# A change to a kernel

A Trainium2 kernel in raw Bass. Each change is traced through the code before it is run; then its result is given, and at the end why.

## The inputs

The reference program's inputs, by name, type and shape:

~~~text
L0_attn_h_t: float32 [1, 2048, 128]
L0_attn_W_DQ: float32 [128, 32]
L0_attn_b_DQ: float32 [32]
L0_attn_W_UQ: float32 [32, 1024]
L0_attn_b_UQ: float32 [1024]
L0_attn_W_DKV: float32 [128, 32]
L0_attn_b_DKV: float32 [32]
L0_attn_W_UK: float32 [32, 1024]
L0_attn_b_UK: float32 [1024]
L0_attn_W_UV: float32 [32, 1024]
L0_attn_b_UV: float32 [1024]
L0_attn_W_QR: float32 [32, 256]
L0_attn_b_QR: float32 [256]
L0_attn_W_KR: float32 [128, 32]
L0_attn_b_KR: float32 [32]
L0_attn_W_O: float32 [1024, 128]
L0_attn_b_O: float32 [128]
L0_ffn_gate_w: float32 [8, 128]
L0_ffn_down_w: float32 [8, 64, 128]
L0_ffn_down_b: float32 [8, 64]
L0_ffn_up_w: float32 [8, 128, 64]
L0_ffn_up_b: float32 [8, 128]
L1_attn_W_emb: float32 [2048, 128]
L1_attn_W_anchor: float32 [64, 64]
L1_attn_W_out: float32 [128, 1024]
L1_attn_b_out: float32 [128]
L1_ffn_w_gate: float32 [128, 8]
L1_ffn_w_g: float32 [8, 128, 176]
L1_ffn_w_u: float32 [8, 128, 176]
L1_ffn_w_d: float32 [8, 176, 128]
~~~

## The kernel

This version passes the check below. Parts that the changes do not touch are left out, as marked.

~~~python
from contextlib import ExitStack
import concourse.bass as bass
from concourse import mybir
ALU = mybir.AluOpType
ACT = mybir.ActivationFunctionType
AX = mybir.AxisListType
F32 = mybir.dt.float32
F32R = mybir.dt.float32r
U32 = mybir.dt.uint32
P = 128
BLK = 512
TPB = BLK // P
EPS = 1e-5
def build_kernel(nc, d, out):
    S, D = d["L0_attn_h_t"].shape[1:]
    NT = S // P
    NB = S // BLK
    C = d["L0_attn_W_DQ"].shape[1]
# ... lines 19 to 25 left out
    with ctx:
        def sb(name, shape, dt=F32):
            return ctx.enter_context(nc.sbuf_tensor(name, shape, dt))
        def sem(name):
            return ctx.enter_context(nc.semaphore(name))
        ps = ctx.enter_context(nc.psum_tensor("ps", [P, 8, BLK], F32))
        X = sb("X", [P, NT, D])
        ident = sb("ident", [P, P])
        ones_row = sb("ones_row", [1, P])
        mhalf = sb("mhalf", [P, TPB])
        E = d["L0_ffn_gate_w"].shape[0]
        BN = d["L0_ffn_down_w"].shape[1]
# ... lines 38 to 40 left out
        M1 = d["L1_ffn_w_g"].shape[2]
# ... lines 42 to 49 left out
        half_eye = sb("half_eye", [P, BN])
        iota8 = sb("iota8", [P, E])
# ... lines 52 to 58 left out
        g_bias = sb("g_bias", [P, D])
        spread = sb("spread", [P, E, M1], F32R)
# ... lines 61 to 70 left out
        hT = sb("hT", [P, NB, BLK])
        hn = sb("hn", [P, NT, D])
        prep = ExitStack()
        def sb(name, shape, dt=F32, stack=prep):
            return stack.enter_context(nc.sbuf_tensor(name, shape, dt))
        spread_f = sb("spread_f", [P, E, M1])
# ... lines 77 to 92 left out
        def sb(name, shape, dt=F32):
            return ctx.enter_context(nc.sbuf_tensor(name, shape, dt))
        anchors2 = sb("anchors2", [P, P])
# ... lines 96 to 118 left out
        def sb(name, shape, dt=F32, stack=attn):
            return stack.enter_context(nc.sbuf_tensor(name, shape, dt))
# ... lines 121 to 129 left out
        key = sb("key", [P, KBUF, S], F32R)
        q_rows = sb("q_rows", [P, NB, BLK], F32R)
        q_cols = sb("q_cols", [P, NB, BLK], F32R)
# ... lines 133 to 144 stand in the diff
        s_wT_ps, s_wT, s_place = sem("s_wT_ps"), sem("s_wT"), sem("s_place")
        s_a_ps, s_wah, s_wal, s_kb_ps, s_kb = sem("s_a_ps"), sem("s_wah"), sem("s_wal"), sem("s_kb_ps"), sem("s_kb")
        s_bias, s_bkm = sem("s_bias"), sem("s_bkm")
        s_kk_ps, s_cq_ps, s_val_ps = sem("s_kk_ps"), sem("s_cq_ps"), sem("s_val_ps")
        s_kkh, s_cqh, s_kk, s_cq, s_val, s_qcol = (sem(n) for n in ("s_kkh", "s_cqh", "s_kk", "s_cq", "s_val", "s_qcol"))
        s_g_ps, s_g, s_b_ps, s_gb, s_gbias = sem("s_g_ps"), sem("s_g"), sem("s_b_ps"), sem("s_gb"), sem("s_gbias")
        RING = NT
        CPB = NT // 2
        NBLK = H * NB
        NCHUNK = NBLK * CPB
        NG = P // C
        NW = NT // (2 * NG)
        VSUM = (2, 3)
        ADDS = NT - NG - len(VSUM)
# ... lines 159 to 165 stand in the diff
        den_sb = sb("den_sb", [P, BLK])
        den = sb("den", [P, 2, NG, TPB])
        mx = sb("mx", [P, 2, TPB, 4])
        u_sb = sb("u_sb", [P, 2, BLK])
        dsum = sb("dsum", [P, 2, TPB])
        rden = sb("rden", [P, 2, TPB])
        s_aside = sem("s_aside")
        s_kps, s_kh, s_key = sem("s_kps"), sem("s_kh"), sem("s_key")
        s_mps, s_mrd, s_sel = sem("s_mps"), sem("s_mrd"), sem("s_nmx")
        s_shift = sem("s_shift")
# ... lines 176 to 181 stand in the diff
        turn = 0
        for x in range(2 * LEAD):
            place_item(("rows", x), 3 + x % 4)
        for n in range(NBLK):
            todo = []
            for slot in range(CPB):
                lin = CPB * n + slot + LEAD
                if lin < NCHUNK:
                    todo += [("rows", 2 * lin), ("rows", 2 * lin + 1)]
                if slot == 0 and n + KLEAD < NBLK:
# ... lines 192 to 210 stand in the diff
            return late.enter_context(nc.sbuf_tensor(name, shape, dt))
        hT_hi = sb("hT_hi", [P, S], F32R)
        hT_lo = sb("hT_lo", [P, S], F32R)
        w_hi = [sb(f"w_hi{n}", [P, E * M1], F32R) for n in range(3)]
        with ExitStack() as over:
            w_lo = [over.enter_context(nc.sbuf_tensor(f"w_lo{n}", [P, E * M1], F32R)) for n in range(3)]
        w_raw = [sb(f"w_raw{n}", [P, E * M1]) for n in range(3)]
        cen = emb[:, :, :].rearrange("p (b t) d -> p b (t d)", b=2).rearrange("p b (h a) -> p b h a", a=A)
        prb_hT = hT[:, :, :].rearrange("p (b x) n -> p b (x n)", b=2).rearrange("p b (h a) -> p b h a", a=A)
# ... lines 220 to 235 left out
        def layernorm(tag, wait_x, whole, by_scalar=NB, signals=None, first=0):
            names = ("st", "mv", "ve", "rstd", "hn", "ps", "hT", "lo") + (("nmr", "hns") if by_scalar < NB else ())
            s = signals or {n: sem(f"s_{tag}_{n}") for n in names}
# ... lines 239 to 266 left out
            def norm(eng, b):
# ... lines 268 to 295 left out
        s_an_ps, s_an, s_up_ps, s_upx, s_wo_ps, s_wo = (sem(n) for n in ("s_an_ps", "s_an", "s_up_ps", "s_upx", "s_wo_ps", "s_wo"))
        s_wa_ps, s_wa2, s_wa_lo, s_wv_ps, s_wv = sem("s_wa_ps"), sem("s_wa2"), sem("s_wa_lo"), sem("s_wv_ps"), sem("s_wv")
        s_sumd, s_pool_ps, s_pooled, s_lg, s_gv, s_ge, s_oh = (sem(n) for n in ("s_sumd", "s_pool_ps", "s_pooled", "s_lg", "s_gv", "s_ge", "s_oh"))
# ... lines 299 to 332 left out
        ln0, ln0_stats, ln0_pool, ln0_norm, ln0_pe, ln0_act, _, _ = layernorm("ln0", lambda dve, b: dve.wait_ge(s_acc, NBLK - NB + b + 1), True, NB,
                                                                                   ln_signals, NB)
        ln1, ln1_stats, ln1_pool, ln1_norm, ln1_pe, ln1_act, ln1_lo, ln1_normed = layernorm("ln1", lambda dve, b: dve.wait_ge(s_x2, b + 1), False, 1)
        with nc.Block() as block:
            @block.sync
            def _(sp):
# ... lines 339 to 373 left out
                sp.dma_start(b_out[:, :], d["L1_attn_b_out"].rearrange("(a n) -> a n", a=1).to_broadcast([P, D])).then_inc(ld_l1a, 16)
                def denominators(n):
                    sp.wait_ge(s_densb, n + 1)
                    if n >= 2:
                        sp.wait_ge(s_rden, 2 * (n - 1))
                    with nc.allow_non_contiguous_dma("4 x 128 x 4 words"):
                        for g in range(NG):
                            sp.dma_start(den[:, n % 2, g, :], den_sb[C * g:C * g + 1, :].rearrange("a (p i) -> a p i", i=TPB)).then_inc(s_dend, 16)
                for n in range(NBLK):
                    k = n % NB
                    if n >= 2:
                        denominators(n - 2)
# ... lines 386 to 388 left out
                    else:
                        sp.wait_ge(s_sc, NT * (n - NB + 1))
                    with nc.allow_non_contiguous_dma("128 x 4 words into one row"):
# ... lines 392 to 398 stand in the diff
                                 d[f"L1_ffn_{name}"].rearrange("e d m -> d e m")).then_inc(ld_l1f, 16)
                sp.dma_start(w_raw[2][:, :].rearrange("p (c n) -> p c n", c=CH),
                             d["L1_ffn_w_d"].rearrange("e m d -> (e m) d").rearrange("(c p) d -> p c d", p=P)).then_inc(ld_l1f, 16)
                out_v = out.rearrange("a (t p) d -> p (a t) d", p=P)
                for b in range(NB):
                    sp.wait_ge(s_x4, b + 1)
                    sp.dma_start(out_v[:, TPB * b:TPB * (b + 1), :], X[:, TPB * b:TPB * (b + 1), :]).then_inc(s_out, 16)
                sp.wait_ge(s_out, 16 * NB)
            @block.scalar
            def _(act):
# ... lines 409 to 445 left out
                def queries_hi(b, bank):
                    act.wait_ge(s_cq_ps, b + 1)
                    act.activation(q_rows[:, b, :], ps[:, bank, :], ACT.Identity, bias=unit[:, B_CQM:B_CQM + 1],
                                   scale=unit[:, M_CQ:M_CQ + 1]).then_inc(s_cqh, 1)
                def absorbed_hi(m):
                    act.wait_ge(s_a_ps, m + 1)
                    act.copy(wa_hi[:, 4 * m:4 * (m + 1), :], ps[:, A_BANK[m], :].rearrange("p (h c) -> p h c", h=4)).then_inc(s_wah, 1)
                def folded():
                    for m in range(2):
                        act.wait_ge(s_g_ps, m + 1)
                        act.copy(proj[:, 4 * m:4 * (m + 1), :], ps[:, BANK["folded", m], :].rearrange("p (h n) -> p h n", h=4)).then_inc(s_g, 1)
                def keys_hi(e, bank):
# ... lines 458 to 461 left out
                    act.activation(key[:, h % KBUF, b * BLK:(b + 1) * BLK], ps[:, bank, :], ACT.Identity, bias=kcol_m[:, h:h + 1],
                                   scale=unit[:, M_KEY:M_KEY + 1]).then_inc(s_kh, 1)
                def sums(n):
                    act.wait_ge(s_pv, NW * (n + 1))
                    if n >= 2:
                        act.wait_ge(s_ops, n - 1)
                    act.copy(u_sb[:, n % 2, :].rearrange("r (i p) -> r i p", i=TPB),
                             ps[:, U, :].rearrange("r (p i) -> r i p", i=TPB)).then_inc(s_usb, 1)
                def sums_out(n):
# ... lines 471 to 477 stand in the diff
                    if g >= RING and t == 0:
                        act.wait_ge(s_pv, NW * (n - 1) + 1)
                        act.wait_ge(s_sum, ADDS * (n - 1) + 6)
                    elif g >= RING and t == NT // 2:
                        act.wait_ge(s_pv, NW * n)
                        act.wait_ge(s_sum, ADDS * n)
                    act.activation(prob[:, g % RING, :], ps[:, g % 3, :], ACT.Exp, scale=SCALE).then_inc(s_exp, 1)
# ... lines 485 to 502 left out
                latents_hi(3, 2)
                keys_hi(2, U)
                keys_hi(3, 0)
# ... lines 506 to 517 stand in the diff
                            if n < 2:
                                queries_hi(n + 2, BANK["queries", n + 2])
                        if t == 12 and n == 0:
                            folded()
                        exponential(n, t)
# ... lines 523 to 530 stand in the diff
                act.activation(gate0T[:, :], ps[:, 0, AT_GATE:AT_GATE + E], ACT.Copy, scale=1.0 / S).then_inc(s_an, 1)
                act.wait_ge(s_up_ps, 1)
                act.copy(up_x[:, :, :], ps[:, 7, :].rearrange("p (j n) -> p j n", j=E // 2)).then_inc(s_upx, 1)
                ln0_act(act, 2, 3)
                def anchors_hi(m):
                    act.wait_ge(s_wa_ps, m + 1)
                    act.copy(w_a_hi[:, m * BLK:(m + 1) * BLK], ps[:, 7 - 2 * m, :]).then_inc(s_wa2, 1)
# ... lines 538 to 546 left out
                for m in range(2):
                    act.wait_ge(s_wo_ps, m + 1)
                    act.copy(w_oT[:, 4 * m:4 * (m + 1), :], ps[:, 1 + m, :].rearrange("p (h n) -> p h n", h=4)).then_inc(s_wo, 1)
# ... lines 550 to 556 left out
                act.copy(sel_dT[:, :], ps[:, 3, 0:P]).then_inc(s_sdT, 1)
# ... lines 558 to 648 left out
            def _(pool):
                done = [0]
                def step(ins):
                    ins.then_inc(s_const, 1)
                    done[0] += 1
                    pool.wait_ge(s_const, done[0])
# ... lines 655 to 662 left out
                def one_at(c, r):
                    step(pool.affine_select(out=unit[:, c:c + 1], in_=unit[:, c:c + 1], compare_op=ALU.not_equal, fill=1.0, base=-r,
                                            pattern=[[0, 1]], channel_multiplier=1))
                step(pool.memset(ident[:, :], 0.0))
                step(pool.affine_select(out=ident[:, :], in_=ident[:, :], compare_op=ALU.not_equal, fill=1.0, base=0,
                                        pattern=[[-1, P]], channel_multiplier=1))
                step(pool.memset(mhalf[:, :], -0.5))
                step(pool.memset(place[:, :], 0.0))
                for x in range(3):
                    step(pool.affine_select(out=place[:, x * C:(x + 1) * C], in_=place[:, x * C:(x + 1) * C], compare_op=ALU.not_equal,
                                            fill=1.0, base=0, pattern=[[-1, C]], channel_multiplier=1))
                pool.affine_select(out=place[:, ONE0:ONE1], in_=place[:, ONE0:ONE1], compare_op=ALU.not_equal, fill=1.0, base=-C,
                                   pattern=[[0, 2]], channel_multiplier=1).then_inc(s_place, 1)
# ... lines 676 to 684 left out
                step(pool.memset(unit[2 * C:3 * C, M_CQ:M_CQ + 1], 1.0))
                step(pool.memset(unit[2 * C:P, M_KK:M_KK + 1], 1.0))
# ... lines 687 to 689 left out
                pool.wait_ge(ld_p, 16 * N_LD_P)
                pool.tensor_tensor(b_kk[:, 1:2], b_kk[:, 0:1], unit[:, M_KK:M_KK + 1], ALU.mult).then_inc(s_bkm, 1)
                pool.tensor_tensor(unit[:, B_CQM:B_CQM + 1], unit[:, B_CQ:B_CQ + 1], unit[:, M_CQ:M_CQ + 1], ALU.mult).then_inc(s_bias, 1)
# ... lines 693 to 741 stand in the diff
                        done += 1
                        pool.wait_ge(s_sum, done)
                    for x in (2, 3):
                        pool.wait_ge(s_exp, NT * n + NG * g + x + 1)
# ... lines 746 to 760 stand in the diff
                pool.tensor_copy(gate1_hi[:, :], gate1[:, :]).then_inc(s_g1, 1)
                pool.wait_ge(s_g1, 1)
                pool.tensor_tensor(gate1_lo[:, :], gate1[:, :], gate1_hi[:, :].bitcast(F32), ALU.subtract).then_inc(s_g1, 1)
                pool.wait_ge(s_b0, 1)
                pool.wait_ge(ln0["hn"], 2 * NT)
                for b in range(NB):
                    xb = X[:, TPB * b:TPB * (b + 1), :]
                    pool.tensor_tensor(xb, xb, bias0[:, :].unsqueeze(1).to_broadcast([P, TPB, D]), ALU.add).then_inc(s_xb, 1)
# ... lines 769 to 771 left out
                for t in range(NT + 1):
                    if t < NT - 1:
# ... lines 774 to 776 left out
                        pool.tensor_tensor(phalf[t % 2], prb[t % 3][:, :, 0:A // 2], prb[t % 3][:, :, A // 2:A], ALU.add).then_inc(s_half, 1)
                    if t >= 1:
# ... lines 779 to 782 left out
                        pool.tensor_tensor(nrm[u % 3][:, :, :], prb[u % 3],
                                           trec[:, u % 2, :].unsqueeze(2).to_broadcast([P, H1, A]), ALU.mult).then_inc(s_nr, 1)
                        if 4 <= u < 4 + NB:
                            b = u - 4
                            xb = X[:, TPB * b:TPB * (b + 1), :]
# ... lines 788 to 803 left out
            def _(dve):
                def norm_stats(b):
                    dve.wait_ge(ld_x[b], 16)
                    for i in range(TPB):
                        dve.bn_stats(stats[:, b % 2, i, :], X[:, TPB * b + i, :]).then_inc(s_st, 1)
# ... lines 809 to 811 left out
                def norm(b):
# ... lines 813 to 816 left out
                def latents_lo(b, bank):
                    cols = slice(b * BLK, (b + 1) * BLK)
                    dve.wait_ge(s_kkh, b + 1)
                    dve.scalar_tensor_tensor(out=kk[:, cols], in0=ps[:, bank, :], scalar=b_kk[:, 0:1], in1=kk[:, cols].bitcast(F32),
                                             op0=ALU.add, op1=ALU.subtract).then_inc(s_kk, 1)
                def queries_lo(b, bank):
                    dve.wait_ge(s_cqh, b + 1)
                    dve.scalar_tensor_tensor(out=q_rows[:, b, :], in0=ps[:, bank, :], scalar=unit[:, B_CQ:B_CQ + 1],
                                             in1=q_rows[:, b, :].bitcast(F32), op0=ALU.add, op1=ALU.subtract).then_inc(s_cq, 1)
                def absorbed_lo(m):
                    dve.wait_ge(s_wah, m + 1)
                    heads = slice(4 * m, 4 * (m + 1))
                    dve.tensor_tensor(wa_lo[:, heads, :], ps[:, A_BANK[m], :].rearrange("p (h c) -> p h c", h=4),
                                      wa_hi[:, heads, :].bitcast(F32), ALU.subtract).then_inc(s_wal, 1)
                def keys_lo(e, bank):
                    h, b = e // NB, e % NB
                    part_of = key[:, h % KBUF, b * BLK:(b + 1) * BLK]
                    dve.wait_ge(s_kh, e + 1)
                    dve.scalar_tensor_tensor(out=part_of, in0=ps[:, bank, :], scalar=kcol[:, h:h + 1], in1=part_of.bitcast(F32),
# ... lines 836 to 841 stand in the diff
                        dve.tensor_reduce(mx[:, n % 2, c % TPB, at:at + 1], ps[:, BANK["rows", 2 * lin + j], :], AX.X,
                                          ALU.max).then_inc(s_mrd, 1)
                def minus_max(n):
                    dve.wait_ge(s_mrd, 2 * CPB * (n + 1))
                    if n >= 2:
                        dve.wait_ge(s_shift, 16 * (n - 1))
                    dve.tensor_reduce(nmx[:, n % 2, :], mx[:, n % 2, :, :], AX.X, ALU.max, negate=True).then_inc(s_sel, 1)
                def begin_sum(n, g):
                    t = NT * n + NG * g
                    if n >= 2:
# ... lines 852 to 864 stand in the diff
                    dve.tensor_scalar(kcol[:, heads], ps[:, bank, KB_AT + 4 * m:KB_AT + 4 * (m + 1)], unit[:, E_SH:E_SH + 1], None,
                                      ALU.add).then_inc(s_kb, 1)
                    dve.wait_ge(s_kb, 2 * m + 1)
                    dve.tensor_scalar(kcol_m[:, heads], kcol[:, heads], unit[:, M_KEY:M_KEY + 1], None, ALU.mult).then_inc(s_kb, 1)
                def values():
# ... lines 870 to 881 stand in the diff
                    dve.wait_ge(s_rden, 2 * n + 2)
                    for i in range(TPB):
                        xt = X[:, TPB * k + i, :]
                        last = dve.scalar_tensor_tensor(out=xt, in0=ps[:, BANK["out", n], i * P:(i + 1) * P], scalar=rden[:, n % 2, i:i + 1], in1=xt,
                                                        op0=ALU.mult, op1=ALU.add)
                    last.then_inc(s_acc, 1)
# ... lines 888 to 912 left out
                keys_lo(2, U)
                keys_lo(3, 0)
                for lin in range(2, CPB):
                    chunk_max(lin)
                    if lin == 4:
                        dve.wait_ge(s_b_ps, 1)
# ... lines 919 to 927 stand in the diff
                    for slot in range(CPB):
                        lin = CPB * n + slot + LEAD
                        if lin < NCHUNK:
                            chunk_max(lin)
                        if slot == 1 and n + KLEAD < H * NB:
# ... lines 933 to 960 stand in the diff
                dve.tensor_reduce(hsum[:, NB:NB + 1], hsum[:, 0:NB - 1], AX.X, ALU.add).then_inc(s_pooled, 1)
                ln0_norm(dve, 3)
                dve.wait_ge(s_pool_ps, 1)
                dve.wait_ge(s_pooled, 1)
                dve.tensor_tensor(pooled[:, :], ps[:, 0, AT_POOL:AT_POOL + 1], hsum[:, NB:NB + 1], ALU.add).then_inc(s_pooled, 1)
                done = [0]
                def step(ins):
                    ins.then_inc(s_gv, 1)
                    done[0] += 1
                    dve.wait_ge(s_gv, done[0])
# ... lines 971 to 976 left out
                dve.tensor_tensor(g8[:, OH0:OH1 + 1, :], iota8[0:1, :].unsqueeze(1).to_broadcast([1, 2, E]),
                                  g8[:, IDX, 0:2].unsqueeze(2).to_broadcast([1, 2, E]), ALU.is_equal).then_inc(s_oh, 1)
                dve.wait_ge(s_oh_ps, 2)
                dve.tensor_tensor(sel[:, :, :, :].rearrange("p j k c -> p (j k) c"), half_eye[:, :].unsqueeze(1).to_broadcast([P, E, BN]),
                                  ps[:, 0, AT_OH:AT_OH + E].unsqueeze(2).to_broadcast([P, E, BN]), ALU.mult).then_inc(s_pick, 1)
# ... lines 982 to 995 left out
                def stream0(b):
                    dve.wait_ge(s_y0_ps, b + 1)
                    dve.wait_ge(s_xb, b + 1)
                    xb = X[:, TPB * b:TPB * (b + 1), :]
# ... lines 1000 to 1055 left out
                def stream(b):
                    dve.wait_ge(s_o1_ps, b + 1)
                    dve.wait_ge(s_xo, b + 1)
                    xb = X[:, TPB * b:TPB * (b + 1), :]
# ... lines 1060 to 1108 left out
                for n in range(NS):
# ... lines 1110 to 1135 left out
                    if n % CH == 8 and n > CH or n == NS - 1:
                        o = n // CH if n == NS - 1 else n // CH - 1
                        dve.wait_ge(s_yt_ps, o + 1)
                        xb = X[:, TPB * o:TPB * (o + 1), :]
                        dve.tensor_tensor(xb, ps[:, 7, :].rearrange("p (i n) -> p i n", i=TPB), xb, ALU.add).then_inc(s_x4, 1)
            @block.tensor
            def _(pe):
# ... lines 1143 to 1151 left out
                def spin(count, bank):
                    for _ in range(count):
                        pe.matmul(ps[:, bank, 0:P], ident[:, :], ident[:, :], start=True, stop=True)
                def latents(b, bank):
                    pe.matmul(ps[:, bank, :], w_kk[:, :], hT[:, b, :], start=True, stop=True).then_inc(s_kk_ps, 1)
                def queries(b, bank):
                    pe.matmul(ps[:, bank, :], w_cq[:, :], hT[:, b, :], start=True, stop=True).then_inc(s_cq_ps, 1)
                def values(t):
                    return pe.matmul(ps[:, U, t * C:(t + 1) * C], hT[:, t // TPB, t % TPB * P:(t % TPB + 1) * P], w_kk[:, 0:C],
                                     start=True, stop=True)
# ... lines 1162 to 1167 left out
                def key_biases(m, bank):
                    for h in range(4 * m, 4 * (m + 1)):
                        last = pe.matmul(ps[:, bank, KB_AT + h:KB_AT + h + 1], uqT[:, h, :], ukb[:, h:h + 1], start=True, stop=True)
                    last.then_inc(s_kb_ps, 1)
# ... lines 1172 to 1185 left out
                def half_rows(lin, j):
# ... lines 1187 to 1191 left out
                    if h == 0 and c == 0 and j == 0:
                        pe.wait_ge(s_cq, k + 1)
                    c0 = (2 * half + j) * BLK
                    pe.matmul(ps[:, BANK["rows", 2 * lin + j], :], q_rows[:, k, i * P:(i + 1) * P], key[:, h % KBUF, c0:c0 + BLK],
                              start=True, stop=True).then_inc(s_mps, 1)
                def rows(lin):
                    half_rows(lin, 0)
                    half_rows(lin, 1)
                def scores(n, t):
# ... lines 1201 to 1203 left out
                    if g >= 3:
                        pe.wait_ge(s_exp, g - 2)
                    pe.matmul(ps[:, g % 3, :], key[:, n // NB % KBUF, t * P:(t + 1) * P], q_cols[:, n % NB, :],
                              start=True, stop=True).then_inc(s_sc, 1)
                def bank_read(item):
                    kind, x = BEFORE[item]
                    if kind == "rows":
                        pe.wait_ge(s_mrd, x + 1)
                    elif kind == "keys":
                        pe.wait_ge(s_key, x + 1)
                    elif kind == "queries":
# ... lines 1215 to 1220 stand in the diff
                        pe.wait_ge(s_acc, x + 1)
                def output(n):
                    bank_read(("out", n))
                    pe.wait_ge(s_usb, n + 1)
                    if n == 0:
                        pe.wait_ge(s_g, 2)
                    for i in range(TPB):
                        last = pe.matmul(ps[:, BANK["out", n], i * P:(i + 1) * P], u_sb[:, n % 2, i * P:(i + 1) * P], proj[:, n // NB, :],
                                         start=True, stop=True)
                    last.then_inc(s_ops, 1)
                def weighted(n, w):
                    if w == 0 and n >= 1:
# ... lines 1233 to 1254 stand in the diff
                pe.wait_ge(ld_k, 16 * N_LD_K)
                pe.wait_ge(s_zero, 2)
                pe.wait_ge(s_hT, 1)
# ... lines 1258 to 1272 left out
                pe.wait_ge(s_wal, 1)
                pe.wait_ge(s_kk, 1)
                pe.wait_ge(s_cq, 1)
# ... lines 1276 to 1295 left out
                rows(3)
                for h in range(H):
                    last = pe.matmul(ps[0:1, 1, 0:D], uvT[:, h, C:C1], w_o[:, h, :], start=(h == 0), stop=(h == H - 1))
                last.then_inc(s_b_ps, 1)
                chunks_read(3)
                rows(4)
                chunks_read(4)
                rows(5)
# ... lines 1304 to 1323 stand in the diff
                        scores(n, 2 * slot)
                        if lin < NCHUNK:
                            bank_read(("rows", 2 * lin))
                            half_rows(lin, 0)
                        scores(n, 2 * slot + 1)
                        if lin < NCHUNK:
                            bank_read(("rows", 2 * lin + 1))
                            half_rows(lin, 1)
                        if slot == 0 and n + KLEAD < H * NB:
                            bank_read(("keys", n + KLEAD))
                            keys(n + KLEAD, BANK["keys", n + KLEAD])
# ... lines 1335 to 1374 stand in the diff
                last.then_inc(s_up_ps, 1)
                pe.wait_ge(ln0["hT"], NB + 1)
                ln0_pe(pe, 2, 3)
                for m in range(2):
                    for q in range(4):
                        hp = 4 * m + q
                        last = pe.transpose(ps[:, 1 + m, q * P:(q + 1) * P], w_out[:, hp * P:(hp + 1) * P], ident[:, :])
                    last.then_inc(s_wo_ps, 1)
                def anchor_weights(m):
                    if m == 0:
                        pe.wait_ge(s_upx, 1)
                    else:
                        pe.wait_ge(s_acc, NBLK)
# ... lines 1388 to 1656 left out
def kernel(**inputs):
# ... lines 1658 to 1668 left out
    for i, (shape, dtype) in enumerate(_OUTS):
        dt = _mybir.dt.from_np(_np.dtype(dtype))
        outs.append(nc.dram_tensor(f"out_{i}_dram", shape, dt, kind="ExternalOutput").ap())
# ... lines 1672 to 1675 left out
~~~

## The check

Each version is built for the chip and then run in the instruction-level simulator with its race detector on. The run must end, and the outputs must be finite and agree with the reference within bounds. A version can fail by a data race, a semaphore race, a deadlock, NaN or inf, wrong values, a read of memory that it has not written, or a refusal by the build. The simulator fills memory that was never written with NaN and refuses most reads of bytes that still belong to an earlier tile.

## Change 1, to the kernel above

~~~diff
--- before.py
+++ after.py
@@ -133,12 +133,13 @@
         val = sb("val", [P, NT, C])
         proj = sb("proj", [P, H, D])
         ones_v = sb("ones_v", [P, C])
+        mean_v = sb("mean_v", [P, 1])
         nmx = sb("nmx", [P, 2, TPB], F32R)
         E_SH, E_ONE, M_KEY, M_CQ, M_KK, B_CQ, B_CQM = range(7)
         ld_x = [sem(f"ld_x{b}") for b in range(NB)]
         ld_k, ld_p, ld_u, ld_q, ld_w = sem("ld_k"), sem("ld_p"), sem("ld_u"), sem("ld_q"), sem("ld_w")
         N_LD_K, N_LD_P, N_LD_U, N_LD_Q, N_LD_W = 3, 7, 4, 4, 5
-        N_ONES, N_CONST = 16, 17
+        N_ONES, N_CONST = 16, 18
         s_const, s_zero, s_unit = sem("s_const"), sem("s_zero"), sem("s_unit")
         s_st, s_mv, s_ve, s_rstd, s_hn = sem("s_st"), sem("s_mv"), sem("s_ve"), sem("s_rstd"), sem("s_hn")
         s_hT_ps, s_hT = sem("s_hT_ps"), sem("s_hT")
@@ -159,7 +160,7 @@
         LEAD = CPB + 2
         KLEAD = NB
         U = 7
-        A_BANK = (4, U)
+        A_BANK = (4, 2)
         KB_AT = H * C1
         prob = sb("prob", [P, RING, BLK])
         part = sb("part", [P, 2, NG, BLK])
@@ -176,6 +177,7 @@
         s_sc, s_exp, s_pv, s_sum = sem("s_sc"), sem("s_exp"), sem("s_pv"), sem("s_sum")
         s_usb, s_ops, s_rden, s_acc = sem("s_usb"), sem("s_ops"), sem("s_rden"), sem("s_acc")
         s_ones, s_densb, s_dend = sem("s_ones"), sem("s_densb"), sem("s_dend")
+        s_den_ps = sem("s_den_ps")
         BANK, BEFORE, holds = {}, {}, {}
         def place_item(item, bank):
             BANK[item], BEFORE[item], holds[bank] = bank, holds.get(bank), item
@@ -192,19 +194,18 @@
                     todo += [("keys", n + KLEAD)] + ([("queries", n + 2)] if n < 2 else [])
                 if slot == 5 and n == 0:
                     todo += [("folded", 0), ("folded", 1)]
-                if slot == 3 and 1 <= n < NBLK - 1:
+                if slot == 3 and 2 <= n < NBLK - 1:
+                    todo.append(("out", n - 2))
+                if slot == 4 and 1 <= n < NBLK - 1:
                     todo.append(("sums", n - 1))
-                if slot == 7 and 1 <= n < NBLK - 1:
+                if slot == 7 and n == NBLK - 2:
                     todo.append(("out", n - 1))
             for item in todo:
                 place_item(item, 3 + turn % 4)
                 turn += 1
-        for item, bank in ((("norm", 0), 3), (("sums", NBLK - 2), 6), (("norm", 1), 4), (("out", NBLK - 2), 5),
-                           (("sums", NBLK - 1), 6), (("out", NBLK - 1), 5)):
+        for item, bank in ((("sums", NBLK - 1), 6), (("norm", 0), 3), (("sums", NBLK - 2), 5), (("out", NBLK - 2), 5), (("norm", 1), 4),
+                           (("out", NBLK - 1), 5)):
             place_item(item, bank)
-        LAST_SUMS = 7
-        def added(n):
-            return ADDS if n < NBLK - 1 else ADDS - 5
         attn.close()
         late = ctx.enter_context(ExitStack())
         def sb(name, shape, dt=F32):
@@ -392,7 +393,6 @@
                         sp.dma_start(q_cols[SH:SH + 1, k, :].bitcast(F32).rearrange("a (p i) -> a p i", i=TPB),
                                      nmx[:, n % 2, :].bitcast(F32)).then_inc(s_shift, 16)
                 denominators(NBLK - 2)
-                denominators(NBLK - 1)
                 sp.wait_ge(s_acc, NBLK)
                 for n, name in enumerate(("w_g", "w_u")):
                     sp.dma_start(w_raw[n][:, :].rearrange("p (e m) -> p e m", e=E),
@@ -471,7 +471,11 @@
                     act.wait_ge(s_ones, n + 1)
                     if n >= 1:
                         act.wait_ge(s_dend, 16 * NG * n)
-                    act.copy(den_sb[:, :], ps[:, BANK["sums", n], :]).then_inc(s_densb, 1)
+                    if n < NBLK - 1:
+                        act.copy(den_sb[:, :], ps[:, BANK["sums", n], :]).then_inc(s_densb, 1)
+                    else:
+                        act.copy(den_sb[:, :].rearrange("r (i p) -> r i p", i=TPB),
+                                 ps[:, BANK["sums", n], :].rearrange("r (p i) -> r i p", i=TPB)).then_inc(s_densb, 1)
                 def exponential(n, t):
                     g = NT * n + t
                     act.wait_ge(s_sc, g + 1)
@@ -506,12 +510,12 @@
                 act.wait_ge(s_b_ps, 2)
                 act.copy(g_bias[:, :], ps[:, 1, 0:D]).then_inc(s_gbias, 1)
                 absorbed_hi(1)
-                queries_hi(1, 2)
+                queries_hi(1, 0)
                 for n in range(NBLK):
                     for t in range(NT):
                         if t == 4 and n >= 1:
                             sums(n - 1)
-                        if t == 8 and n >= 1:
+                        if t == (10 if n < NBLK - 1 else 8) and n >= 1:
                             sums_out(n - 1)
                         if t == 2 and n + KLEAD < H * NB:
                             keys_hi(n + KLEAD, BANK["keys", n + KLEAD])
@@ -523,8 +527,8 @@
                         if n == NBLK - 1 and t == 8:
                             ln0_act(act, 0, 3)
                 ln0_act(act, 1, 4)
+                sums_out(NBLK - 1)
                 sums(NBLK - 1)
-                sums_out(NBLK - 1)
                 act.wait_ge(s_an_ps, 1)
                 act.copy(anchors2[0:A, 0:A], ps[0:A, 0, 0:A]).then_inc(s_an, 1)
                 act.copy(anchors2[A:P, A:P], ps[0:A, 0, 0:A]).then_inc(s_an, 1)
@@ -693,49 +697,41 @@
                 rstd_of(3)
                 step(pool.memset(ones_row[:, :], 1.0))
                 step(pool.memset(ones_v[:, :], 1.0))
+                step(pool.memset(mean_v[:, :], 1.0 / C))
                 assert done[0] == N_CONST
                 def columns(b):
                     pool.wait_ge(s_cq, b + 1)
                     pool.tensor_copy(q_cols[:, b, :].rearrange("r (p i) -> r i p", i=TPB),
                                      q_rows[:, b, :].bitcast(F32).rearrange("r (i p) -> r i p", i=TPB)).then_inc(s_qcol, 1)
                     pool.wait_ge(s_qcol, b + 1)
-                columns(0)
-                columns(1)
                 def add_bias(b):
                     pool.wait_ge(s_gbias, 1)
                     xb = X[:, TPB * b:TPB * (b + 1), :]
-                    return pool.tensor_tensor(xb, xb, g_bias[:, :].unsqueeze(1).to_broadcast([P, TPB, D]), ALU.add)
+                    pool.tensor_tensor(xb, xb, g_bias[:, :].unsqueeze(1).to_broadcast([P, TPB, D]), ALU.add).then_inc(s_aside, 1)
                 def spread_row(r, rows):
                     v = spread_f[r:r + rows, :, :]
-                    return pool.affine_select(out=v, in_=v, compare_op=ALU.is_equal, fill=0.0, base=0,
-                                              pattern=[[-1, E], [0, M1]], channel_multiplier=1)
-                def aside(n):
-                    if n < NB:
-                        ins = add_bias(n)
-                    elif n == NB:
-                        ins = pool.memset(spread_f[:, :, :], 1.0)
-                    elif n == NB + 1:
-                        ins = spread_row(0, 32)
-                    elif n == NB + 2:
-                        ins = spread_row(32, E)
-                    elif n == NB + 3:
-                        ins = pool.tensor_copy(spread[:, :, :], spread_f[:, :, :])
-                    elif n == NB + 4:
-                        ins = pool.tensor_tensor(half_eye[:, :], ident[:, 0:BN], ident[:, BN:P], ALU.add)
-                    elif n == NB + 5:
-                        ins = pool.iota(iota8[:, :], [[1, E]], base=0, channel_multiplier=0, allow_small_or_imprecise_dtypes=True)
-                    else:
-                        ins = pool.memset(anchors2[:, :], 0.0)
-                    ins.then_inc(s_aside, 1)
-                    pool.wait_ge(s_aside, n + 1)
+                    step(pool.affine_select(out=v, in_=v, compare_op=ALU.is_equal, fill=0.0, base=0,
+                                            pattern=[[-1, E], [0, M1]], channel_multiplier=1))
+                columns(0)
+                step(pool.memset(spread_f[:, :, :], 1.0))
+                spread_row(0, 32)
+                spread_row(32, E)
+                step(pool.tensor_copy(spread[:, :, :], spread_f[:, :, :]))
+                step(pool.tensor_tensor(half_eye[:, :], ident[:, 0:BN], ident[:, BN:P], ALU.add))
+                step(pool.iota(iota8[:, :], [[1, E]], base=0, channel_multiplier=0, allow_small_or_imprecise_dtypes=True))
+                add_bias(0)
+                add_bias(1)
+                columns(1)
+                add_bias(2)
+                add_bias(3)
                 def sums(n, g):
                     total = part[:, n % 2, g, :]
                     p = [prob[:, (NT * n + t) % RING, :] for t in range(NG * g, NG * (g + 1))]
-                    done = ADDS * n + (3 * g - sum(x < g for x in VSUM) if n < NBLK - 1 or g == 0 else 3)
+                    done = ADDS * n + 3 * g - sum(x < g for x in VSUM)
                     if n >= 2 and g == 0:
                         pool.wait_ge(s_ones, n - 1)
                     if g in VSUM:
-                        pool.wait_ge(s_sumd, len(VSUM) * n + (VSUM.index(g) + 1 if n < NBLK - 1 else 4))
+                        pool.wait_ge(s_sumd, len(VSUM) * n + VSUM.index(g) + 1)
                     else:
                         pool.wait_ge(s_exp, NT * n + NG * g + 2)
                         pool.tensor_tensor(total, p[0], p[1], ALU.add).then_inc(s_sum, 1)
@@ -746,15 +742,14 @@
                         pool.tensor_tensor(total, total, p[x], ALU.add).then_inc(s_sum, 1)
                         done += 1
                         pool.wait_ge(s_sum, done)
-                for n in range(NBLK):
-                    for g in range(NG) if n < NBLK - 1 else (0, VSUM[0]):
+                for n in range(NBLK - 1):
+                    for g in range(NG):
                         sums(n, g)
-                        if n >= NBLK - 2 and g == 0:
-                            ln0_pool(pool, n - (NBLK - 2))
-                        if g == 0 and n < 2 * NB + 3:
-                            aside(n)
-                            if n < 2:
-                                columns(n + 2)
+                        if g == 0 and n < 2:
+                            columns(n + 2)
+                        if n == NBLK - 2 and g >= 2:
+                            ln0_pool(pool, g - 2)
+                pool.memset(anchors2[:, :], 0.0).then_inc(s_aside, 1)
                 ln0_pool(pool, 2)
                 ln0_pool(pool, 3)
                 pool.wait_ge(ld_l0, 16 * N_LD_L0)
@@ -836,6 +831,12 @@
                                              op0=ALU.add, op1=ALU.subtract).then_inc(s_key, 1)
                 def chunk_max(lin):
                     n, c = lin // CPB, lin % CPB
+                    if lin < LEAD:
+                        at = 2 * (c // TPB)
+                        dve.wait_ge(s_mps, 2 * lin + 2)
+                        dve.tensor_reduce(mx[:, n % 2, c % TPB, at:at + 2], ps[:, BANK["rows", 2 * lin]:BANK["rows", 2 * lin] + 2, :], AX.X,
+                                          ALU.max).then_inc(s_mrd, 2)
+                        return
                     for j in range(2):
                         at = 2 * (c // TPB) + j
                         dve.wait_ge(s_mps, 2 * lin + j + 1)
@@ -852,13 +853,6 @@
                         dve.wait_ge(s_ones, n - 1)
                     dve.wait_ge(s_exp, t + 2)
                     dve.tensor_tensor(part[:, n % 2, g, :], prob[:, t % RING, :], prob[:, (t + 1) % RING, :], ALU.add).then_inc(s_sumd, 1)
-                def end_sum(n, g, done):
-                    t = NT * n + NG * g
-                    total = part[:, n % 2, g, :]
-                    for x in (2, 3):
-                        dve.wait_ge(s_exp, t + x + 1)
-                        dve.wait_ge(s_sumd, done + x - 2)
-                        dve.tensor_tensor(total, total, prob[:, (t + x) % RING, :], ALU.add).then_inc(s_sumd, 1)
                 def key_biases(m, bank):
                     heads = slice(4 * m, 4 * (m + 1))
                     dve.wait_ge(s_kb_ps, m + 1)
@@ -870,12 +864,17 @@
                     dve.wait_ge(s_val_ps, 1)
                     dve.tensor_tensor(val[:, :, :], ps[:, U, :].rearrange("p (t c) -> p t c", c=C),
                                       b_v[:, :].unsqueeze(1).to_broadcast([P, NT, C]), ALU.add).then_inc(s_val, 1)
+                def denominators(n):
+                    if n < NBLK - 1:
+                        dve.wait_ge(s_dend, 16 * NG * (n + 1))
+                        dve.tensor_reduce(dsum[:, n % 2, :], den[:, n % 2, :, :].rearrange("p g i -> p i g"), AX.X, ALU.add).then_inc(s_rden, 1)
+                        dve.wait_ge(s_rden, 2 * n + 1)
+                        dve.reciprocal(rden[:, n % 2, :], dsum[:, n % 2, :]).then_inc(s_rden, 1)
+                    else:
+                        dve.wait_ge(s_den_ps, 1)
+                        dve.reciprocal(rden[:, n % 2, :], ps[:, BANK["sums", n], 0:TPB]).then_inc(s_rden, 2)
                 def accumulate(n):
                     k = n % NB
-                    dve.wait_ge(s_dend, 16 * NG * (n + 1))
-                    dve.tensor_reduce(dsum[:, n % 2, :], den[:, n % 2, :, :].rearrange("p g i -> p i g"), AX.X, ALU.add).then_inc(s_rden, 1)
-                    dve.wait_ge(s_rden, 2 * n + 1)
-                    dve.reciprocal(rden[:, n % 2, :], dsum[:, n % 2, :]).then_inc(s_rden, 1)
                     dve.wait_ge(s_ops, n + 1)
                     if n < NB:
                         dve.wait_ge(s_aside, k + 1)
@@ -919,9 +918,9 @@
                         dve.wait_ge(ld_w, 16 * N_LD_W)
                         dve.tensor_tensor(g_b[:, :], ps[0:1, 1, 0:D], b_o[:, :], ALU.add).then_inc(s_gb, 1)
                 minus_max(0)
-                queries_lo(1, 2)
+                queries_lo(1, 0)
                 absorbed_lo(1)
-                key_biases(1, 0)
+                key_biases(1, 1)
                 for lin in range(CPB, LEAD):
                     chunk_max(lin)
                 for n in range(NBLK):
@@ -933,28 +932,33 @@
                             keys_lo(n + KLEAD, BANK["keys", n + KLEAD])
                             if n < 2:
                                 queries_lo(n + 2, BANK["queries", n + 2])
-                        if slot == 4 and n == 0:
+                        if slot == 1 and 2 <= n < NBLK - 1:
+                            denominators(n - 2)
+                        if slot == 2 and n == 0:
                             values()
-                        if slot == 2 and n == NBLK - 2:
-                            ln0_norm(dve, 0)
-                        elif slot == 3 and n == NBLK - 1:
-                            ln0_norm(dve, 1)
-                        elif slot == 4 and n == NBLK - 1:
-                            begin_sum(n, 1)
-                            end_sum(n, 1, len(VSUM) * n + 1)
-                        if slot == 5:
-                            if n + 1 < NBLK:
-                                minus_max(n + 1)
+                        if slot == 3 and 2 <= n < NBLK - 1:
+                            accumulate(n - 2)
+                        if slot == 5 and n < NBLK - 1:
+                            minus_max(n + 1)
                             begin_sum(n, VSUM[0])
-                        if slot == 7:
+                        if slot == 6 and n < NBLK - 1:
                             begin_sum(n, VSUM[1])
-                            if n == NBLK - 1:
-                                end_sum(n, VSUM[1], len(VSUM) * n + 5)
-                            if n >= 1:
+                        if n == NBLK - 2 and slot == 7:
+                            ln0_stats(dve, 0)
+                            denominators(n - 1)
+                            accumulate(n - 1)
+                            ln0_stats(dve, 1)
+                        if n == NBLK - 1:
+                            if slot == 0:
+                                ln0_norm(dve, 0)
+                            elif slot == 3:
+                                ln0_norm(dve, 1)
+                            elif slot == 7:
+                                denominators(n - 1)
                                 accumulate(n - 1)
-                            if n >= NBLK - 3:
-                                ln0_stats(dve, n - (NBLK - 3))
+                                ln0_stats(dve, 2)
                 ln0_norm(dve, 2)
+                denominators(NBLK - 1)
                 accumulate(NBLK - 1)
                 ln0_stats(dve, 3)
                 dve.wait_ge(ln0["hT"], NB + 3)
@@ -1215,6 +1219,8 @@
                         pe.wait_ge(s_cq, x + 1)
                     elif kind == "folded":
                         pe.wait_ge(s_g, x + 1)
+                    elif kind == "norm":
+                        pe.wait_ge(ln0["hT"], NB + x + 1)
                     elif kind == "sums":
                         pe.wait_ge(s_densb, x + 1)
                     elif kind == "out":
@@ -1233,22 +1239,37 @@
                         pe.wait_ge(s_usb, n)
                     if w == 0 and n == 0:
                         pe.wait_ge(s_val, 1)
-                    tiles = range(2 * NG * w, 2 * NG * (w + 1))
+                    weigh(n, range(2 * NG * w, 2 * NG * (w + 1)))
+                def weigh(n, tiles):
                     pe.wait_ge(s_exp, NT * n + tiles[-1] + 1)
                     for t in tiles:
                         x = t % NG
                         last = pe.matmul(ps[C * x:C * (x + 1), U, :], val[:, t, :], prob[:, (NT * n + t) % RING, :], start=(t < NG), stop=(t >= NT - NG))
-                    last.then_inc(s_pv, 1)
+                    if tiles[-1] % (2 * NG) == 2 * NG - 1:
+                        last.then_inc(s_pv, 1)
                 def totals(n):
                     if n == 0:
                         pe.wait_ge(s_const, N_CONST)
                     bank_read(("sums", n))
-                    pe.wait_ge(s_sum, ADDS * n + added(n))
-                    if n == NBLK - 1:
-                        pe.wait_ge(s_sumd, len(VSUM) * n + LAST_SUMS)
+                    pe.wait_ge(s_sum, ADDS * (n + 1))
                     for g in range(NG):
                         last = pe.matmul(ps[C * g:C * (g + 1), BANK["sums", n], :], ones_v[:, :], part[:, n % 2, g, :], start=True, stop=True)
                     last.then_inc(s_ones, 1)
+                def last_totals(g):
+                    n = NBLK - 1
+                    if g == 0:
+                        bank_read(("sums", n))
+                    pe.wait_ge(s_exp, NT * n + NG * (g + 1))
+                    for x in range(NG):
+                        last = pe.matmul(ps[C * x:C * (x + 1), BANK["sums", n], :], ones_v[:, :], prob[:, (NT * n + NG * g + x) % RING, :],
+                                         start=(g == 0), stop=(g == NG - 1))
+                    if g == NG - 1:
+                        last.then_inc(s_ones, 1)
+                def last_denominators():
+                    pe.wait_ge(s_densb, NBLK)
+                    for i in range(TPB):
+                        last = pe.matmul(ps[:, BANK["sums", NBLK - 1], i:i + 1], den_sb[:, i * P:(i + 1) * P], mean_v[:, :], start=True, stop=True)
+                    last.then_inc(s_den_ps, 1)
                 pe.wait_ge(s_const, 2)
                 spin(14, U)
                 rows_T(0)
@@ -1304,20 +1325,25 @@
                 absorbed(1)
                 chunks_read(5)
                 rows(6)
-                key_biases(1, 0)
                 pe.wait_ge(s_gb, 1)
+                key_biases(1, 1)
                 pe.wait_ge(s_const, N_ONES)
                 pe.matmul(ps[:, 1, 0:D], ones_row[:, :], g_b[:, :], start=True, stop=True).then_inc(s_b_ps, 1)
                 chunks_read(6)
                 rows(7)
-                queries(1, 2)
+                queries(1, 0)
+                for t in range(2 * TPB):
+                    values(t)
                 chunks_read(7)
                 rows(8)
                 chunks_read(8)
                 rows(9)
+                for t in range(2 * TPB, 3 * TPB):
+                    values(t)
                 pe.wait_ge(s_kb, 3)
                 pe.wait_ge(s_gbias, 1)
-                spin(4, 1)
+                pe.wait_ge(s_cq, 2)
+                pe.wait_ge(s_wal, 2)
                 for n in range(NBLK):
                     for slot in range(CPB):
                         lin = CPB * n + slot + LEAD
@@ -1335,40 +1361,47 @@
                             if n < 2:
                                 bank_read(("queries", n + 2))
                                 queries(n + 2, BANK["queries", n + 2])
-                        if 1 <= slot <= 4 and n == 0:
-                            if slot == 1:
-                                pe.wait_ge(s_wal, 2)
-                            for t in range(TPB * (slot - 1), TPB * slot):
+                        if slot == 1 and n == 0:
+                            for t in range(3 * TPB, NT):
                                 last = values(t)
-                            if slot == 4:
-                                last.then_inc(s_val_ps, 1)
+                            last.then_inc(s_val_ps, 1)
                         if slot == 5 and n == 0:
                             bank_read(("folded", 0))
                             bank_read(("folded", 1))
                             folded()
                         if slot == 6:
                             weighted(n, 0)
-                        if n >= 1:
-                            if slot == 1:
-                                weighted(n - 1, 1)
+                        if slot == 1 and n >= 1:
+                            weighted(n - 1, 1)
+                        if slot == 3 and 2 <= n < NBLK - 1:
+                            output(n - 2)
+                        if slot == 4 and 1 <= n < NBLK - 1:
+                            totals(n - 1)
+                        if slot == 7 and n == NBLK - 2:
+                            output(n - 1)
+                        if n == NBLK - 1:
+                            if slot == 2:
+                                last_totals(0)
+                                bank_read(("norm", 0))
+                                ln0_pe(pe, 0, 3)
                             elif slot == 3:
                                 totals(n - 1)
+                            elif slot == 4:
+                                last_totals(1)
                             elif slot == 7:
                                 output(n - 1)
-                        if n == NBLK - 1 and slot == 2:
-                            bank_read(("norm", 0))
-                            ln0_pe(pe, 0, 3)
-                        if n == NBLK - 1 and slot == 7:
-                            bank_read(("norm", 1))
-                            ln0_pe(pe, 1, 4)
-                weighted(NBLK - 1, 1)
-                totals(NBLK - 1)
+                                last_totals(2)
+                                bank_read(("norm", 1))
+                                ln0_pe(pe, 1, 4)
+                                weigh(n, range(2 * NG, 3 * NG))
+                last_totals(3)
+                weigh(NBLK - 1, range(3 * NG, NT))
                 pe.wait_ge(s_exp, NT * NBLK)
                 pe.wait_ge(ld_l1a, 16 * N_LD_L1A)
                 pe.wait_ge(ld_l0, 16 * N_LD_L0)
                 pe.transpose(ps[0:A, 0, 0:A], anchor[:, :], ident[0:A, 0:A])
                 pe.transpose(ps[:, 0, AT_GATE:AT_GATE + E], gate0[:, :], ident[0:E, 0:E]).then_inc(s_an_ps, 1)
-                pe.wait_ge(s_acc, NBLK - 1)
+                last_denominators()
                 output(NBLK - 1)
                 for j in range(E // 2):
                     last = pe.transpose(ps[:, 7, j * P:(j + 1) * P], up0[:, 2 * j:2 * (j + 1), :].rearrange("p e c -> p (e c)"), ident[:, :])
~~~

### Trace

1. Hunks in order.
 - Constants: `mean_v` [P,1]; `N_CONST` 17→18.
 - `A_BANK` (4,7)→(4,2); semaphore `s_den_ps`.
 - Bank plan: `out(n-2)` at slot 3, `sums(n-1)` at slot 4, new tail list; `added` and `LAST_SUMS` go.
 - SP: `denominators(NBLK - 1)` goes.
 - Act: last `sums_out` permutes; `queries_hi(1, 0)`; `sums_out` at t=10; tail order swapped.
 - Pool: `aside` unrolled, mostly through `step`; loop ends at NBLK-2; `anchors2` memset moves after the loop.
 - DVE: two-bank `chunk_max`; `end_sum` goes; `denominators` split from `accumulate`; slots move; key bias 1 in bank 1.
 - PE: "norm" wait, `weigh`, `last_totals`, `last_denominators`, earlier `values`, new slots.

2. Sizes implied: NT=16, NB=4, CPB=8, H=8, NBLK=32, NG=4, C=32, ADDS=10, LEAD=10, NCHUNK=256. One more step after `ones_v` gives 18, so the assert holds. Later `step` calls raise `s_const` past 18, harmless to >= waits. `mean_v` is written before PE's `totals(0)` passes `s_const` >= 18.

3. Bank plan. Turns used: n=0 20, n=1 19, n=2..27 19 each (494), n=28 and 29 18 each; 569 before n=30. In n=30 twelve rows, out 28, sums 29 and out 29 take turns 569..583. Final holders: bank 3 sums 29 (turn 580), bank 4 row 510 (581), bank 5 row 511 (582), bank 6 out 29 (583). Tail: sums 31 on 6 waits `s_acc` 30; norm 0 on 3 waits `s_densb` 30; sums 30 on 5 waits `s_mrd` 512; out 30 waits `s_densb` 31; norm 1 waits row 510; out 31 waits `s_acc` 31. PE issues in the same order as `todo`. The banks close.

4. Does the two-bank maximum read straight banks? For lin<10 the base is 3 or 5, so 3,4 or 5,6; the wait is `2 * lin + 2`, and the increment of 2 keeps totals. The Trainium skill's advanced-details page allows one instruction to read several PSUM banks. Output [P,2] lands in `at:at + 2`. Closed.

5. Early banks. Bank 2 now holds absorbed 1, read by act then DVE (`s_wah`), and scores wait `s_wal` 2. Bank 0 holds queries 1; scores wait `s_cq` 2. Bank 1 holds key biases 1, and PE then writes `ps[:, 1, 0:D]`: can DVE read that bank meanwhile? DVE runs `queries_lo(1, 0)` first, which waits `s_cqh` 2, itself after PE's `queries(1, 0)` and after act's `g_bias` copy, both behind the bank 1 matmul. Matmuls complete in program order by the Trainium skill's TensorE page, so the read is later. Bank 7 carries `values` early: rows already required key block 2, whose `s_key` follows its reader. Closed.

6. Counts at the end. Pool adds end at `s_sum` 310 = 10*31, matching exponential n=31,t=8 and `totals(30)`. `weigh` increments on tiles ending 7 and 15 only, so `s_pv` reaches 64. `s_ones`: 31 from `totals(30)`, 32 from `last_totals(3)`. SP's `denominators(30)` gives `s_dend` 1984 = 64*31, which act's `sums_out(31)` awaits. `s_rden` goes to 62, then +2 = 64.

7. Can the new waits form a cycle? n=30: DVE slot 1 needs `s_dend` 64*29, from act n=29,t=10; slot 7 `denominators(29)` needs `sums_out(29)` at n=30,t=10, fed by PE slot 4; `accumulate(29)` needs `output(29)` at PE slot 7. Pool's `ln0_pool(0)` after group 2 needs `ln0_stats(0)`, which needs accumulate 28 (DVE slot 3) and comes after both `begin_sum`s. Then group 3 completes 310. PE n=31 slot 2 needs `s_acc` 30 and norm 0 at DVE slot 0. Each is upstream; no cycle in the printed lines.

8. Values of the last denominator. Each quadrant row of bank 6 holds the sum of tiles x, x+4, x+8, x+12; `start=(g == 0)` with quadrants separate. The product with 1/C over 128 identical-by-quadrant rows sums four groups. The act copy turns (p i) into i-major, so `den_sb[:, i*P:(i+1)*P]` is query tile i. `reciprocal` reads after `s_den_ps`. Right.

9. The moved `anchors2` memset. Old code: `aside(10)` ran at n=10, waited for `s_aside`, and later Pool adds raised `s_sum`; act's exponentials wait on `s_sum`, so act's copies into `anchors2` were ordered behind it. New code:
 `pool.memset(anchors2[:, :], 0.0).then_inc(s_aside, 1)`
 stands after `sums(30, 3)` and `ln0_pool(pool, 1)`. The other writer is `act.copy(anchors2[0:A, 0:A], ps[0:A, 0, 0:A])`. What orders them?

10. Act's waits before that copy: exponentials need at most `s_sum` 310, raised before the memset. `ln0_act(act, 1, 4)` concerns block 1, whose Pool part precedes the memset (its body is left out). `sums_out(31)` needs `s_ones` 32 and `s_dend` 1984. `sums(31)` needs `s_pv` 64 and `s_ops` 30. Then `act.wait_ge(s_an_ps, 1)`. None names `s_aside`.

11. Indirectly? PE before `s_an_ps`: `totals(30)` needs 310; `last_totals` and `weigh` need `s_exp`; `output(30)` needs `s_densb` 31 and `s_usb` 31; `ln0_pe(pe, 1, 4)` needs block 1; then `ld_l1a`, `ld_l0`. SP's `denominators(30)` needs `s_densb` 31 and `s_rden` 58. The first Pool result after the memset is `ln0_pool(2)`, reaching DVE in `ln0_norm(dve, 2)`; DVE's later results `denominators(31)` and `accumulate(31)` feed nothing that act awaits before the copy. PE's and act's block 2 work, `ln0_pe(pe, 2, 3)` and `ln0_act(act, 2, 3)`, come after the copies. The memset covers all of `anchors2`, so both act copies overlap it with no order. The overview page states that engines run in parallel and meet only through semaphores.

12. Remaining: `add_bias` increments 1..4 match `s_aside` >= k+1 in `accumulate`. `spread`, `half_eye`, `iota8` finish before Pool's sums and are ordered through `s_sum`. What else waits on `s_aside` in left-out lines, or shares the prep space of `spread_f`, is not shown.

13. Weighing: counts, banks and arithmetic close. The unordered writes to `anchors2` by Pool and act remain; in time the memset probably lands well before, so values would likely be right, but a detector that follows semaphore order should report it. The forecast is a data race on `anchors2`; the remaining doubt is an ordering wait inside the left-out layernorm body.

Verdict before the run: it fails with a data race (chance of passing: 20 in 100).

### Result

The version failed with a data race.

~~~text
RaceCondition: Single-core race (core 0)
WRITE(anchors2) without proper synchronization with prior op WRITE(anchors2) which is Pool instruction #364, but this WRITE is only synchronized with Pool instructions through #363.
Prior Instruction I-3569 :  PL Memset out=[dt.float32@anchors2_set:[[128, 128], [1, 128]]] mode=Const constant=0  update:S[s_aside]++1
Current Instruction I-1846 : ACT TensorCopy wait:S[s_an_ps]>=1 out=[dt.float32@anchors2_set:[[128, 64], [1, 64]]] in=[dt.float32@ps_set:[[4096, 64], [1, 64]]]  update:S[s_an]++1
~~~

## Trying a fix

Steps 9 to 11 found it: Pool's memset #364 raises `s_aside`, while Act's copy waits only on `s_an_ps` and is ordered behind Pool #363. After four `add_bias` increments the memset is the fifth, so Act must await `NB + 1`; the memset's late place can stay.

~~~diff
--- before.py
+++ after.py
@@ -531,4 +531,5 @@
                 sums(NBLK - 1)
                 act.wait_ge(s_an_ps, 1)
+                act.wait_ge(s_aside, NB + 1)
                 act.copy(anchors2[0:A, 0:A], ps[0:A, 0, 0:A]).then_inc(s_an, 1)
                 act.copy(anchors2[A:P, A:P], ps[0:A, 0, 0:A]).then_inc(s_an, 1)
~~~

Count 5 on `s_aside` is reached only when the memset completes, so both Act copies follow it. Pool gets there after `ln0_pool(pool, 1)`, which likely feeds the block 1 work that Act has already done, so no cycle is added. The remaining risk is a later race or wrong value, hidden by this one, in the new tail or in left-out lines. A pass is likelier than not. Chance of passing: 83 in 100.

The patched version passed the check.

The run confirms that the wait on `s_aside` orders the pair and closes no cycle; the patched version was not run on a chip. It cures the fault and keeps the change. The wait is one cure and not the only one: the memset could instead stand before Pool's last adds for n = 30, whose `s_sum` Act's exponentials await; that was not run. The forecast's link from `ln0_pool` to Act rests on left-out lines.

## Why change 1 failed

The rule, from the Trainium skill's overview page, is that engines run in parallel and meet only through semaphores. Before the change, `aside(10)` did the memset inside the loop, and later Pool adds raised `s_sum`, on which Act's exponentials wait. The change puts the memset after the last of the adds that Act awaits before its copies.

On a chip too, nothing prevents a late memset from zeroing the copied blocks; how likely that is was not run.

The trace in hindsight. The forecast was right, and steps 9 to 11 decided it.

Step 11 overstates one clause: "PE's and act's block 2 work" is said to "come after the copies". That holds for Act's queue; PE's `ln0_pe(pe, 2, 3)` follows the transposes that raise `s_an_ps`, and no printed line puts it after Act's copies. The finding does not need it.

Step 5's claim that "rows already required key block 2" rests on left-out lines of `half_rows`; step 13's "lands well before" is a guess at timing. The result settles the doubt about the left-out layernorm body: no wait there orders the pair. The patched version's pass supports step 7 in the simulator.

To carry over. When an initialising write moves later on its engine, check that every later read or write of the same bytes by another engine still waits, directly or through a chain of other engines' waits, on a semaphore raised by that write, or by a later compute instruction or an explicit drain of that engine; progress raised before it orders nothing.
